# A change to a kernel

A Trainium2 kernel in Tile for eight cores. Each change is traced through the code before it is run; then its result is given, and at the end why.

## The inputs

From the reference program:

~~~python
kernel_name = 'mk_vit_tower_d1_tok_img768_r4_17e925'
~~~

The reference program's inputs, by name, type and shape, before any split over the cores:

~~~text
x: bfloat16 [64, 224, 224, 3]
L0_tok_W: bfloat16 [3840, 192]
L0_tok_b: bfloat16 [192]
L0_attn_w_attn: bfloat16 [192, 576]
L0_attn_b_attn: bfloat16 [576]
L0_attn_w_proj: bfloat16 [192, 192]
L0_attn_b_proj: bfloat16 [192]
L0_attn_rel_emb: bfloat16 [511, 16]
L0_ffn_Wqk: bfloat16 [192, 384]
L0_ffn_bqk: bfloat16 [384]
L0_ffn_Wv: bfloat16 [3, 192, 64]
L0_ffn_bv: bfloat16 [3, 64]
L0_ffn_conv_w: bfloat16 [64, 1, 3]
L0_ffn_conv_b: bfloat16 [64]
L0_ffn_glob: bfloat16 [4, 64]
L0_ffn_pos_bias: bfloat16 [64, 64]
L0_ffn_Wg1: bfloat16 [192, 32]
L0_ffn_bg1: bfloat16 [32]
L0_ffn_Wg2: bfloat16 [32, 3]
L0_ffn_bg2: bfloat16 [3]
L0_ffn_Wp: bfloat16 [192, 192]
L0_ffn_bp: bfloat16 [192]
~~~

## The kernel

This version passes the check below.

~~~python
from concourse import mybir
BF = mybir.dt.bfloat16
F32 = mybir.dt.float32
FR = mybir.dt.float32r
AF = mybir.ActivationFunctionType
OP = mybir.AluOpType
AX = mybir.AxisListType
def input_shard_spec():
    return {"x": (("core_a", "core_b", "hbm"), None, None, None)}
def kernel(tc, ins, outs):
    nc = tc.nc
    V, S, G, PE = nc.vector, nc.scalar, nc.gpsimd, nc.tensor
    x, out = ins["x"], outs[0]
    NP = 4
    with (
        tc.sbuf_pool(name="cst", bufs=1) as cst,
        tc.sbuf_pool(name="big", bufs=1) as big,
        tc.sbuf_pool(name="wk", bufs=2) as wk,
        tc.sbuf_pool(name="st2", bufs=1) as st2,
        tc.psum_pool(name="psS", bufs=3) as psS,
        tc.psum_pool(name="psY", bufs=1) as psY,
        tc.psum_pool(name="psF", bufs=2) as psF,
        tc.psum_pool(name="psP", bufs=2) as psP,
    ):
        cur = [None]
        turn = [0]
        def mmt(shape=(128, 512), dt=F32):
            turn[0] += 1
            pool = cur[0] or (psF, psP)[turn[0] % 2]
            return pool.tile(list(shape), dt, name="mm", tag="mm")
        st_cm = tc.sbuf_pool(name="st", bufs=1)
        st = st_cm.__enter__()
        Wt = st.tile([128, 2, 5, 576], BF, name="Wt")
        xs = [[st.tile([112, 8, 336], BF, name=f"xs{h}{q}") for q in range(2)] for h in range(2)]
        Wv_ = ins["L0_tok_W"].rearrange("(h p s c) d -> h p s (c d)", h=2, p=128, s=5)
        xv_ = x.rearrange("b (g h i) w c -> h (b g) i (w c)", h=2, i=8)
        nc.sync.dma_start(out=xs[0][0][:], in_=xv_[0][:, :, 0:336])
        nc.sync.dma_start(out=Wt[:, 0], in_=Wv_[0])
        nc.sync.dma_start(out=xs[0][1][:], in_=xv_[0][:, :, 336:672])
        nc.sync.dma_start(out=Wt[:, 1], in_=Wv_[1])
        nc.sync.dma_start(out=xs[1][0][:], in_=xv_[1][:, :, 0:336])
        nc.sync.dma_start(out=xs[1][1][:], in_=xv_[1][:, :, 336:672])
        def load192(name, src, cols, eng):
            r1 = cst.tile([128, cols], BF, name=name + "_r1")
            r2 = cst.tile([128, cols], BF, name=name + "_r2")
            eng.dma_start(out=r1[:], in_=src[0:128, :])
            eng.dma_start(out=r2[0:64, :], in_=src[128:192, :])
            eng.dma_start(out=r2[64:128, :], in_=src[128:192, :])
            return r1, r2
        rows = cst.tile([16, 192], BF, name="rows")
        G.memset(rows[:], 0.0)
        rel = cst.tile([98, 2, 16], BF, name="rel")
        G.memset(rel[:], 0.0)
        ident = cst.tile([128, 128], BF, name="ident")
        G.memset(ident[:], 1.0)
        G.affine_select(out=ident[:], in_=ident[:], pattern=[[1, 128]], compare_op=OP.is_equal, fill=0.0, base=0, channel_multiplier=-1)
        ba = ins["L0_attn_b_attn"].rearrange("(r c) -> r c", r=3)
        nc.sync.dma_start(out=rows[6:7, :], in_=ins["L0_tok_b"].rearrange("(r c) -> r c", r=1))
        nc.sync.dma_start(out=rows[0:3, :], in_=ba)
        watt1, watt2 = load192("watt", ins["L0_attn_w_attn"], 576, nc.sync)
        nc.sync.dma_start(out=rows[3:4, :], in_=ins["L0_attn_b_proj"].rearrange("(r c) -> r c", r=1))
        nc.sync.dma_start(out=rows[4:6, :], in_=ins["L0_ffn_bqk"].rearrange("(r c) -> r c", r=2))
        nc.sync.dma_start(out=rows[8:9, 0:64], in_=ins["L0_ffn_conv_b"].rearrange("(r c) -> r c", r=1))
        nc.sync.dma_start(out=rows[10:13, 0:64], in_=ins["L0_ffn_conv_w"].rearrange("d o j -> (o j) d"))
        re_ = ins["L0_attn_rel_emb"]
        nc.sync.dma_start(out=rel[1:98, 0, :], in_=re_[0:97, :])
        nc.sync.dma_start(out=rel[:, 1, :], in_=re_[97:195, :])
        wpr1, wpr2 = load192("wpr", ins["L0_attn_w_proj"], 192, nc.sync)
        wqk1, wqk2 = load192("wqk", ins["L0_ffn_Wqk"], 384, nc.sync)
        wv1 = cst.tile([128, 3, 64], BF, name="wv_r1")
        wv2 = cst.tile([128, 3, 64], BF, name="wv_r2")
        wvs = ins["L0_ffn_Wv"].rearrange("e c d -> c e d")
        nc.sync.dma_start(out=wv1[:], in_=wvs[0:128])
        nc.sync.dma_start(out=wv2[0:64], in_=wvs[128:192])
        nc.sync.dma_start(out=wv2[64:128], in_=wvs[128:192])
        wg1, wg2_ = load192("wg1", ins["L0_ffn_Wg1"], 32, nc.sync)
        wp1, wp2 = load192("wp", ins["L0_ffn_Wp"], 192, nc.sync)
        def loadb(name, src, n):
            t = cst.tile([98, n], BF, name=name)
            nc.sync.dma_start(out=t[:], in_=src.broadcast_to([98, n]))
            return t
        bg2r = loadb("bg2r", ins["L0_ffn_bg2"].rearrange("(r c) -> r c", r=1), 3)
        bg1r = loadb("bg1r", ins["L0_ffn_bg1"].rearrange("(r c) -> r c", r=1), 32)
        wg2r = loadb("wg2r", ins["L0_ffn_Wg2"].rearrange("(o j) e -> o (j e)", o=1), 96)
        brow = cst.tile([128, 2, 192], BF, name="brow")
        G.memset(brow[:], 0.0)
        nc.sync.dma_start(out=brow[0:1, 0], in_=ins["L0_ffn_bv"].rearrange("(o e) d -> o (e d)", o=1))
        nc.sync.dma_start(out=brow[0:1, 1], in_=ins["L0_ffn_bp"].rearrange("(r c) -> r c", r=1))
        msk = cst.tile([128, 4], F32, name="msk")
        mskh = cst.tile([128, 8], F32, name="mskh")
        V.tensor_reduce(out=mskh[:], in_=ident[:].rearrange("p (h d) -> p h d", d=16), axis=AX.X, op=OP.add)
        for i, d, e in ((2, 8, 0), (3, 8, 1)):
            V.tensor_reduce(out=msk[:, i:i + 1], in_=ident[:].rearrange("p (a e d) -> p a e d", e=2, d=d)[:, :, e, :], axis=AX.XY, op=OP.add)
        ones = cst.tile([128, 128], BF, name="ones")
        V.memset(ones[:], 1.0)
        onesA = cst.tile([128, 128], BF, name="onesA")
        V.memset(onesA[:], 0.0)
        V.memset(onesA[0:64, :], 1.0)
        onesAB = cst.tile([128, 2], BF, name="onesAB")
        V.memset(onesAB[:], 0.0)
        V.memset(onesAB[0:64, 0:1], 1.0)
        V.memset(onesAB[64:128, 1:2], 1.0)
        nhalf = cst.tile([98, 4], F32, name="nhalf")
        V.memset(nhalf[:], -0.5)
        zer = cst.tile([128, 192], BF, name="zer")
        V.memset(zer[:], 0.0)
        I1 = cst.tile([128, 192], FR, name="I1")
        I2A = cst.tile([128, 192], FR, name="I2A")
        I2B = cst.tile([128, 192], FR, name="I2B")
        for t in (I1, I2A, I2B):
            V.tensor_copy(t[:], zer[:])
        V.tensor_copy(I1[:, 0:128], ident[:])
        V.tensor_copy(I2A[0:64, 128:192], ident[0:64, 0:64])
        V.tensor_copy(I2B[64:128, 128:192], ident[64:128, 64:128])
        xT = st2.tile([128, 6, 8, 14, 14], BF, name="xT")
        n = 0
        def pixels(h):
            nonlocal n
            for q in range(2):
                xr = st.tile([112, 7, 384], BF, name="xr", bufs=2)
                rv = xr[:].rearrange("p g (i e) -> p g i e", i=8)
                sv = xs[h][q][:].rearrange("p i (g e) -> p g i e", g=7)
                V.tensor_copy(rv[:, 0:4], sv[:, 0:4])
                S.copy(rv[:, 4:7], sv[:, 4:7])
                for c in range(3):
                    tp = mmt((128, 7, 112), BF)
                    for g in range(7):
                        PE.transpose(tp[:, g, :], xr[:, g].rearrange("p (u c) -> p c u", c=3)[:, c], ident[0:112, 0:112])
                    dst = xT[:, h * 3 + c, :, 7 * q:7 * q + 7, :]
                    src = tp[:].rearrange("p g (b i) -> p b g i", b=8)
                    if n % 2 == 0:
                        V.tensor_copy(dst, src)
                    else:
                        S.copy(dst, src)
                    n += 1
        wM = [[st2.tile([128, 576], BF, name=f"wM{h}{i}") for i in range(2)] for h in range(2)]
        def crops(h):
            for c0 in (0, 288):
                pw = mmt()
                for s in range(5):
                    PE.matmul(pw[:, 0:288], lhsT=ident[:], rhs=Wt[:, h, s, c0:c0 + 288], start=s == 0, stop=s == 4)
                S.copy(wM[h][0][:, c0:c0 + 288], pw[:, 0:288])
                V.tensor_sub(wM[h][1][:, c0:c0 + 288], pw[:, 0:288], wM[h][0][:, c0:c0 + 288])
        pixels(0)
        crops(0)
        crops(1)
        pixels(1)
        xb = [[st.tile([128, 3, 8, 14], BF, name=f"xb{h}{i}") for i in range(2)] for h in range(2)]
        for h in range(2):
            for i in range(2):
                src = xT[:, 3 * h:3 * h + 3, :, 13 * i]
                if h == 0:
                    G.tensor_scalar(out=xb[h][i][:], in0=src, scalar1=msk[:, 2 + i:3 + i], scalar2=None, op0=OP.mult)
                elif i == 0:
                    S.activation(out=xb[h][i][:], in_=src, func=AF.Copy, scale=msk[:, 2 + i:3 + i])
                else:
                    V.tensor_scalar(out=xb[h][i][:], in0=src, scalar1=msk[:, 2 + i:3 + i], scalar2=None, op0=OP.mult)
        pb = mmt()
        PE.matmul(pb[:, 0:16], lhsT=rows[:, 0:128], rhs=ident[0:16, 0:16], start=True, stop=True)
        PE.matmul(pb[0:64, 16:32], lhsT=rows[:, 128:192], rhs=ident[0:16, 0:16], start=True, stop=True)
        PE.matmul(pb[64:128, 16:32], lhsT=rows[:, 128:192], rhs=ident[0:16, 0:16], start=True, stop=True)
        bc = cst.tile([128, 32], F32, name="bc")
        V.tensor_copy(bc[:], pb[:, 0:32])
        def bcol(i, t):
            return bc[:, 16 * t + i:16 * t + i + 1]
        def lost_sets():
            for h in range(2):
                er = 0 if h == 0 else 13
                rest = slice(1, 14) if h == 0 else slice(0, 13)
                allr = slice(0, 14)
                lost = (2, 4) if h == 0 else (1, 3)
                sets = [(h, Wt[:, h, s], allr) for s in lost]
                for i, s in enumerate((3, 4)):
                    sets.append((2, Wt[:, h, s], rest if s in lost else allr))
                for i, s in enumerate((1, 2)):
                    sets.append((3, Wt[:, h, s], rest if s in lost else allr))
                for c in range(3):
                    for i, (sd, w_, rr) in enumerate(sets):
                        xk = xT[:, 3 * h + c]
                        z = xk[:, :, rr, er] if sd < 2 else xb[h][sd - 2][:, c][:, :, rr]
                        yield sd, w_[:, 192 * c:192 * c + 192], rr, z, h == 0 and c == 0 and i == 0, h == 1 and c == 2 and i == 5
        Cs1 = cst.tile([128, 4, 8, 14], F32, name="Cs1")
        Cs2 = cst.tile([128, 4, 4, 14], F32, name="Cs2")
        def border():
            C1 = mmt()
            c1v = C1[:, 0:448].rearrange("p (s b t) -> p s b t", s=4, b=8)
            for sd, w_, rr, z, st_, sp_ in lost_sets():
                PE.matmul(c1v[:, sd, :, rr], lhsT=w_[:, 0:128], rhs=z, start=st_, stop=sp_, skip_group_check=True)
            V.tensor_copy(Cs1[:].rearrange("p a b c -> p (a b c)"), C1[:, 0:448])
            C2 = mmt()
            c2v = C2[:, 0:224].rearrange("p (s b t) -> p s b t", s=4, b=4)
            for sd, w_, rr, z, st_, sp_ in lost_sets():
                zp = z.rearrange("p (b two) t -> p two b t", two=2)
                for ab in range(2):
                    PE.matmul(c2v[64 * ab:64 * ab + 64, sd, :, rr], lhsT=w_[:, 128:192], rhs=zp[:, ab], start=st_, stop=sp_, skip_group_check=True)
            S.copy(Cs2[:].rearrange("p a b c -> p (a b c)"), C2[:, 0:224])
        hT = [big.tile([128, 588], FR, name=f"h_{p}") for p in range(NP)]
        def embed(p):
            h_ = hT[p]
            mats = [(k, i, wM[k // 3][i][:, 192 * (k % 3):192 * (k % 3) + 192]) for h in range(2) for i in range(2) for k in range(3 * h, 3 * h + 3)]
            I_ = mmt() if p > 1 else psS.tile([128, 512], F32, name="s")
            for n_, (k, i, w_) in enumerate(mats):
                PE.matmul(I_[:, 0:392], lhsT=w_[:, 0:128], rhs=xT[:, k, 2 * p:2 * p + 2], start=n_ == 0, stop=n_ == 11)
                if p > 0 and n_ % 3 == 2:
                    yield
            V.tensor_scalar(out=h_[:, 0:392].rearrange("p (b i j) -> p b i j", b=2, i=14), in0=I_[:, 0:392].rearrange("p (b j i) -> p b i j", b=2, i=14), scalar1=bcol(6, 0), scalar2=None, op0=OP.add)
            yield
            J_ = mmt() if p > 1 else (psS.tile([128, 512], F32, name="s") if p == 0 else psY.tile([128, 512], F32, name="ydt"))
            for n_, (k, i, w_) in enumerate(mats):
                for ab in range(2):
                    PE.matmul(J_[64 * ab:64 * ab + 64, 0:196], lhsT=w_[:, 128:192], rhs=xT[:, k, 2 * p + ab], start=n_ == 0, stop=n_ == 11)
            S.activation(out=h_[:, 392:588].rearrange("p (i j) -> p i j", i=14), in_=J_[:, 0:196].rearrange("p (j i) -> p i j", i=14), func=AF.Identity, bias=bcol(6, 1))
            if p == 0:
                yield
            hv1 = h_[:, 0:392].rearrange("p (b i j) -> p b i j", b=2, i=14)
            hv2 = h_[:, 392:588].rearrange("p (i j) -> p i j", i=14)
            for s in range(4):
                for hv, cs in ((hv1, Cs1[:, s, 2 * p:2 * p + 2]), (hv2, Cs2[:, s, p])):
                    a = hv[..., 13 * s, :] if s < 2 else hv[..., 13 * (s - 2)]
                    (V if p == 0 else G).tensor_sub(a, a, cs)
            yield
        def make(name, r1, r2, cols, center):
            k1 = cst.tile([128, cols], BF, name=name + "_k1") if center else r1
            kA = cst.tile([128, cols], BF, name=name + "_kA")
            kB = cst.tile([128, cols], BF, name=name + "_kB")
            G.memset(kA[64:128, :], 0.0)
            G.memset(kB[0:64, :], 0.0)
            if not center:
                G.tensor_copy(kA[0:64, :], r2[0:64])
                G.tensor_copy(kB[64:128, :], r2[64:128])
                return k1, kA, kB
            for c0 in range(0, cols, 288):
                c1 = min(cols, c0 + 288)
                w = c1 - c0
                pm = mmt()
                PE.matmul(pm[:, 0:w], lhsT=ones[:], rhs=r1[:, c0:c1], start=True, stop=False)
                PE.matmul(pm[:, 0:w], lhsT=onesA[:], rhs=r2[:, c0:c1], start=False, stop=True)
                V.scalar_tensor_tensor(out=k1[:, c0:c1], in0=pm[:, 0:w], scalar=-1.0 / 192, in1=r1[:, c0:c1], op0=OP.mult, op1=OP.add)
                V.scalar_tensor_tensor(out=kA[0:64, c0:c1], in0=pm[0:64, 0:w], scalar=-1.0 / 192, in1=r2[0:64, c0:c1], op0=OP.mult, op1=OP.add)
                V.scalar_tensor_tensor(out=kB[64:128, c0:c1], in0=pm[64:128, 0:w], scalar=-1.0 / 192, in1=r2[64:128, c0:c1], op0=OP.mult, op1=OP.add)
            return k1, kA, kB
        def second(name, W, c0):
            k1, kA, kB = W
            t = cst.tile([128, 3, 128], BF, name=name + "_P")
            cs = slice(c0 + 128, c0 + 192)
            G.memset(t[:], 0.0)
            G.tensor_copy(t[:, 0, 0:64], k1[:, cs])
            G.tensor_copy(t[:, 1, 64:128], k1[:, cs])
            G.tensor_copy(t[0:64, 2, 0:64], kA[0:64, cs])
            G.tensor_copy(t[64:128, 2, 64:128], kB[64:128, cs])
            return t
        Watt = make("watt", watt1[:], watt2[:], 576, True)
        Pq, Pk = second("aq", Watt, 0), second("ak", Watt, 192)
        rel8 = cst.tile([98, 2, 8, 16], BF, name="rel8")
        for hf in range(2):
            V.tensor_copy(rel8[:, hf], rel[:, hf:hf + 1, :].broadcast_to([98, 8, 16]))
        pr = mmt()
        for hf in range(2):
            PE.matmul(pr[:, 98 * hf:98 * hf + 98], lhsT=rel8[:, hf].rearrange("p a b -> p (a b)"), rhs=ident[0:98, 0:98], start=True, stop=True)
        relT = cst.tile([128, 2, 196], F32, name="relT")
        for t in range(2):
            V.tensor_scalar(out=relT[:, t], in0=pr[:, 0:196], scalar1=bcol(1, t), scalar2=None, op0=OP.add)
        e0 = embed(0)
        next(e0)
        next(e0)
        border()
        next(e0)
        vaug = [cst.tile([98, 2, 12, 17], BF, name=f"vaug{i}") for i in range(4)]
        vaf = [cst.tile([98, 2, 3, 65], BF, name=f"vaf{i}") for i in range(4)]
        for t in vaug:
            G.memset(t[:, :, :, 16], 1.0)
        for t in vaf:
            G.memset(t[:, :, :, 64], 1.0)
        ra = cst.tile([98, 8, 24], F32, name="ra")
        rf = cst.tile([98, 8, 6], F32, name="rf")
        def lin(W, P, c0, r1, r2, p1, p2):
            k1, kA, kB = W
            PE.matmul(p1, lhsT=k1[:, c0:c0 + 128], rhs=r1, start=True, stop=False)
            PE.matmul(p1[:, 0], lhsT=kA[:, c0:c0 + 128], rhs=r2, start=False, stop=False)
            PE.matmul(p1[:, 1], lhsT=kB[:, c0:c0 + 128], rhs=r2, start=False, stop=True)
            PE.matmul(p2, lhsT=P[:, 0], rhs=r1[:, 0], start=True, stop=False)
            PE.matmul(p2, lhsT=P[:, 1], rhs=r1[:, 1], start=False, stop=False)
            PE.matmul(p2, lhsT=P[:, 2], rhs=r2, start=False, stop=True)
        def v1v(t):
            return t[:, 0:392].rearrange("p (b t) -> p b t", b=2)
        def square(h, name):
            sqc[0] += 1
            sq = sql[sqc[0] % len(sql)]
            S.activation(out=sq[:, 0:588], in_=h[:], func=AF.Square)
            return sq
        sql = [cst.tile([128, 618], BF, name=f"sq{i}") for i in range(3)]
        sqc = [0]
        onesF = cst.tile([128, 2], FR, name="onesF")
        onesFAB = cst.tile([128, 2, 2], FR, name="onesFAB")
        V.tensor_copy(onesF[:], ones[:, 0:2])
        for i in range(2):
            V.tensor_copy(onesFAB[:, :, i], onesAB[:])
        for t in sql:
            G.memset(t[:, 588:618], 0.0)
        def token_sums(o, src, w, wAB, n):
            for f in range(2):
                for b in range(2):
                    PE.matmul(o[:, 2 * f + b], lhsT=src[:, 196 * b + 98 * f:196 * b + 98 * f + n], rhs=w, start=True, stop=False)
                    PE.matmul(o[:, 2 * f + b], lhsT=src[:, 392 + 98 * f:392 + 98 * f + n], rhs=wAB[:, b], start=False, stop=True)
        def rstd_of(s1, s2):
            m = wk.tile([98, 4], F32, name="lm")
            e = wk.tile([98, 4], F32, name="le")
            r = wk.tile([98, 4], F32, name="lr")
            rb = wk.tile([98, 4, 64], BF, name="lrb")
            V.tensor_scalar(out=m[:], in0=s1, scalar1=1.0 / 192, scalar2=None, op0=OP.mult)
            V.tensor_scalar(out=e[:], in0=s2, scalar1=1.0 / 192, scalar2=1e-5, op0=OP.mult, op1=OP.add)
            V.tensor_mul(m[:], m[:], m[:])
            V.tensor_sub(e[:], e[:], m[:])
            G.tensor_tensor(out=r[:], in0=e[:], in1=nhalf[:], op=OP.pow)
            V.tensor_copy(rb[:], r[:].rearrange("p (t o) -> p t o", o=1).broadcast_to([98, 4, 64]))
            return r, rb
        def normalise(h, rb, name):
            p1, p2 = mmt(), mmt()
            for f in range(2):
                for b in range(2):
                    PE.matmul(p1[:, 196 * b + 98 * f:196 * b + 98 * f + 98], lhsT=rb[:, 2 * f + b, 0:1].broadcast_to([98, 128]), rhs=ident[0:98, 0:98], start=True, stop=True)
                PE.matmul(p2[:, 98 * f:98 * f + 98], lhsT=rb[:, 2 * f:2 * f + 2].rearrange("p a b -> p (a b)"), rhs=ident[0:98, 0:98], start=True, stop=True)
            n = wk.tile([128, 588], BF, name=name)
            V.tensor_mul(n[:, 0:392], h[:, 0:392], p1[:, 0:392])
            V.tensor_mul(n[:, 392:588], h[:, 392:588], p2[:, 0:196])
            return n[:, 0:392].rearrange("p (b t) -> p b t", b=2), n[:, 392:588]
        ptl = [[cst.tile([98, 422], BF, name=f"pt{i}_{k}") for i in range(n)] for k, n in enumerate((7, 5, 5))]
        ptc = [0, 0, 0]
        kal = [cst.tile([128, 618], BF, name=f"ka{i}") for i in range(2)]
        fkl = [cst.tile([128, 618], BF, name=f"fk{i}") for i in range(2)]
        for t in ptl[0] + ptl[1] + ptl[2]:
            G.memset(t[:, 196:422], 0.0)
        for t in kal + fkl:
            G.memset(t[:, 588:618], 0.0)
        qfl = [cst.tile([128, 6, 196], BF, name=f"qf{i}") for i in range(2)]
        for t in qfl:
            G.memset(t[0:64, 2:4], 0.0)
            G.memset(t[0:64, 5], 0.0)
            G.memset(t[64:128, 0:2], 0.0)
            G.memset(t[64:128, 4], 0.0)
        def probs(mms, diag, n, scale, kind=0):
            s = psS.tile([128, 512], F32, name="s")
            for c0, k, q in mms:
                w = 1
                for z in q.shape[1:]:
                    w *= z
                PE.matmul(s[:, c0:c0 + w], lhsT=k, rhs=q, start=True, stop=True)
            ptc[kind] += 1
            pt = ptl[kind][ptc[kind] % len(ptl[kind])]
            S.activation(out=pt[:, 0:n], in_=s[0:98, 0:n], func=AF.Exp, scale=scale)
            d = pt[:, 0:n].rearrange("p (z t) -> p z t", t=98)[:, 0::diag]
            G.affine_select(out=d, in_=d, pattern=[[0, n // 98 // diag], [1, 98]], compare_op=OP.is_ge, fill=0.0, base=0, channel_multiplier=-1)
            return pt
        def pv(yd, i, pa, ca, pb, cb, va):
            PE.matmul(yd[:, 0, i], lhsT=pa[:, ca:ca + 128], rhs=va[:, 0, i], start=True, stop=True)
            PE.matmul(yd[:, 1, i], lhsT=pa[:, ca + 98:ca + 226], rhs=va[:, 0, i], start=True, stop=False)
            PE.matmul(yd[:, 1, i], lhsT=pb[:, cb:cb + 128], rhs=va[:, 1, i], start=False, stop=True)
        def to_features(tk, name):
            tp = mmt((128, 588), BF)
            for i in range(3):
                for f in range(2):
                    PE.transpose(tp[:, 196 * i + 98 * f:196 * i + 98 * f + 98], tk[:, f, 128 * i:128 * i + 128], ident[0:98, 0:98])
            y = wk.tile([128, 588], BF, name=name)
            S.copy(y[:], tp[:])
            return y[:, 0:392].rearrange("p (b t) -> p b t", b=2), y[:, 392:588]
        def scale_tokens(tk, b, ydh, rr, d):
            nh = 192 // d
            yv = ydh.rearrange("p (f h) d -> p f h d", f=2)
            rv = rr.rearrange("p (f h o) -> p f h o", f=2, o=1)
            for h0, h1, o in ((0, 128 // d, 128 * b), (128 // d, nh, 256 + 64 * b)):
                V.tensor_mul(
                    tk[:, :, o:o + (h1 - h0) * d].rearrange("p f (h d) -> p f h d", d=d),
                    yv[:, :, h0:h1, 0:d],
                    rv[:, :, h0:h1].broadcast_to([98, 2, h1 - h0, d]),
                )
        st_a = {}
        def pre(p):
            h = hT[p]
            sq = square(h, "sq")
            ps = mmt()
            s1 = ps[0:98, 0:8].rearrange("p (t o) -> p t o", o=2)
            s2 = ps[:, 8:12].rearrange("p (t o) -> p t o", o=1)
            token_sums(s1, h, onesF[:], onesFAB[:], 98)
            token_sums(s2, sq, ones[:, 0:1], onesAB[:].rearrange("p (a o) -> p a o", o=1), 128)
            r, rb = rstd_of(s1[:, :, 0], s2[0:98, :, 0])
            yield
            n1, n2 = normalise(h, rb, "n")
            yield
            pq1, pq2 = mmt(), mmt()
            lin(Watt, Pq, 0, n1, n2, v1v(pq1), pq2[:, 0:196])
            qs = wk.tile([128, 588], BF, name="qs")
            S.activation(out=qs[:, 0:392], in_=pq1[:, 0:392], func=AF.Identity, bias=bcol(0, 0))
            S.activation(out=qs[:, 392:588], in_=pq2[:, 0:196], func=AF.Identity, bias=bcol(0, 1))
            pk1, pk2 = mmt(), mmt()
            lin(Watt, Pk, 192, n1, n2, v1v(pk1), pk2[:, 0:196])
            k = kal[p % 2]
            V.tensor_add(k[:, 0:392].rearrange("p (b t) -> p b t", b=2), v1v(pk1), relT[:, 0:1].broadcast_to([128, 2, 196]))
            V.tensor_add(k[:, 392:588], pk2[:, 0:196], relT[:, 1])
            yield
            Q1 = wk.tile([128, 8, 2, 196], BF, name="Q1")
            Q2 = wk.tile([128, 8, 196], BF, name="Q2")
            for i in range(8):
                V.tensor_scalar(out=Q1[:, i].rearrange("p b t -> p (b t)"), in0=qs[:, 0:392], scalar1=mskh[:, i:i + 1], scalar2=None, op0=OP.mult)
            for i in range(8):
                V.tensor_scalar(out=Q2[:, i], in0=qs[:, 392:588], scalar1=mskh[:, i:i + 1], scalar2=None, op0=OP.mult)
            yield
            for b in range(2):
                pvv = mmt()
                for hf in range(2):
                    o = pvv[0:98, 192 * hf:192 * hf + 192]
                    ts = slice(98 * hf, 98 * hf + 98)
                    PE.matmul(o, lhsT=n1[:, b, ts], rhs=Watt[0][:, 384:576], start=True, stop=False)
                    PE.matmul(o, lhsT=n2[:, ts], rhs=Watt[1 + b][:, 384:576], start=False, stop=True)
                va = vaug[2 * (p % 2) + b]
                S.copy(va[:].rearrange("p f h d -> p (f h) d")[:, :, 0:16], pvv[0:98, 0:384].rearrange("p (g d) -> p g d", d=16))
                yield
            st_a[p] = (Q1, Q2, k)
        st_g = {}
        def attention1(p):
            h = hT[p]
            Q1, Q2, k = st_a[p]
            tk = wk.tile([98, 2, 384], BF, name="yt")
            for b in range(2):
                va = vaug[2 * (p % 2) + b]
                ydt = psY.tile([128, 512], F32, name="ydt")
                yd = ydt[:, 0:408].rearrange("p (f h d) -> p f h d", f=2, h=12)
                for g in range(3):
                    Q = Q1[:, 4 * g:4 * g + 4, b] if g < 2 else Q2[:, 4 * b:4 * b + 4]
                    o = 196 * b if g < 2 else 392
                    pa = [probs([(0, k[:, o:o + 128], Q[:, 2 * i:2 * i + 2])], 2, 392, 0.25) for i in range(2)]
                    pb = probs([(0, k[:, o + 98:o + 226], Q[:, :, 98:196])], 1, 392, 0.25)
                    for i in range(4):
                        pv(yd, 4 * g + i, pa[i // 2], 196 * (i % 2), pb, 98 * i, va)
                    yield
                rr = ra[:, 2 * p + b]
                ydh = ydt[0:98, 0:408].rearrange("p (g d) -> p g d", d=17)
                V.reciprocal(rr, ydh[:, :, 16])
                scale_tokens(tk, b, ydh, rr, 16)
                yield
            st_y[p] = tk
        st_y = {}
        def project(p):
            h = hT[p]
            y1, y2 = to_features(st_y[p], "yT")
            pr1, pr2 = mmt(), mmt()
            lin(Wpr, Ppr, 0, y1, y2, v1v(pr1), pr2[:, 0:196])
            g = wk.tile([128, 588], FR, name="g")
            V.scalar_tensor_tensor(out=g[:, 0:392], in0=pr1[:, 0:392], scalar=bpj[:, 0:1], in1=h[:, 0:392], op0=OP.add, op1=OP.add)
            V.scalar_tensor_tensor(out=g[:, 392:588], in0=pr2[:, 0:196], scalar=bpj[:, 1:2], in1=h[:, 392:588], op0=OP.add, op1=OP.add)
            st_g[p] = g
            yield
        def gate(a):
            pz = wk.tile([98, 4, 3, 33], F32, name="gp")
            V.tensor_scalar(out=a[:], in0=a[:], scalar1=0.0, scalar2=None, op0=OP.max)
            V.tensor_tensor(out=pz[:], in0=a[:].rearrange("p t (o j) -> p t o j", o=1).broadcast_to([98, 4, 3, 33]), in1=wg2x[:].rearrange("p (o e) j -> p o e j", o=1).broadcast_to([98, 4, 3, 33]), op=OP.mult)
            L = wk.tile([98, 4, 3], F32, name="L")
            V.tensor_reduce(out=L[:].rearrange("p t e -> p (t e)"), in_=pz[:].rearrange("p t e j -> p (t e) j"), axis=AX.X, op=OP.add)
            m = wk.tile([98, 4], F32, name="gm")
            z = wk.tile([98, 4], F32, name="gz")
            mb = lambda z: z[:].rearrange("p (t o) -> p t o", o=1).broadcast_to([98, 4, 3])
            g = wk.tile([98, 4, 3], F32, name="gg")
            V.tensor_reduce(out=m[:], in_=L[:], axis=AX.X, op=OP.max)
            V.tensor_sub(g[:], L[:], mb(m))
            S.activation(out=g[:], in_=g[:], func=AF.Exp)
            V.tensor_reduce(out=z[:], in_=g[:], axis=AX.X, op=OP.add)
            V.reciprocal(z[:], z[:])
            V.tensor_mul(g[:], g[:], mb(z))
            w = wk.tile([98, 4, 3], F32, name="gw")
            V.tensor_sub(w[:], g[:], mb(z))
            S.activation(out=w[:], in_=w[:], func=AF.Exp)
            kp = wk.tile([98, 4, 3], F32, name="gk")
            t = wk.tile([98, 4, 1], F32, name="gt")
            V.tensor_tensor(out=t[:], in0=g[:, :, 0:1], in1=g[:, :, 1:2], op=OP.min)
            V.tensor_tensor(out=kp[:, :, 2:3], in0=g[:, :, 2:3], in1=t[:], op=OP.is_gt)
            V.tensor_tensor(out=t[:], in0=g[:, :, 1:2], in1=g[:, :, 0:1], op=OP.is_le)
            V.tensor_mul(t[:], t[:], kp[:, :, 2:3])
            V.tensor_scalar(out=kp[:, :, 1:2], in0=t[:], scalar1=-1.0, scalar2=1.0, op0=OP.mult, op1=OP.add)
            V.scalar_tensor_tensor(out=kp[:, :, 0:1], in0=t[:], scalar=1.0, in1=kp[:, :, 2:3], op0=OP.add, op1=OP.subtract)
            V.tensor_mul(w[:], w[:], kp[:])
            V.tensor_reduce(out=m[:], in_=w[:], axis=AX.X, op=OP.add)
            V.reciprocal(m[:], m[:])
            V.tensor_mul(w[:], w[:], mb(m))
            return w
        def ffn(p, cc):
            yield from project(p)
            g = st_g[p]
            sq = square(g, "sqf")
            ph = mmt()
            hid = ph[0:98, 0:136].rearrange("p (t o) -> p t o", o=34)
            s2 = ph[:, 136:140].rearrange("p (t o) -> p t o", o=1)
            token_sums(hid, g, Wg[:], WgAB, 98)
            token_sums(s2, sq, ones[:, 0:1], onesAB[:].rearrange("p (a o) -> p a o", o=1), 128)
            r, rb = rstd_of(hid[:, :, 32], s2[0:98, :, 0])
            ga = gal[p % 2]
            V.tensor_mul(ga[:, :, 0:32], hid[:, :, 0:32], r[:].rearrange("p (t o) -> p t o", o=1).broadcast_to([98, 4, 32]))
            V.tensor_add(ga[:, :, 0:32], ga[:, :, 0:32], bg1v)
            yield
            n1, n2 = normalise(g, rb, "nf")
            yield
            pq1, pq2 = mmt(), mmt()
            lin(Wqk, Pfq, 0, n1, n2, v1v(pq1), pq2[:, 0:196])
            qf = qfl[p % 2]
            qr = wk.tile([64, 2, 196], BF, name="qr")
            V.tensor_scalar(out=qr[:].rearrange("p b t -> p (b t)"), in0=pq1[0:64, 0:392], scalar1=bc[0:64, 4:5], scalar2=None, op0=OP.add)
            V.tensor_scalar(out=qf[64:128, 2:4].rearrange("p b t -> p (b t)"), in0=pq1[64:128, 0:392], scalar1=bc[64:128, 4:5], scalar2=None, op0=OP.add)
            S.activation(out=qf[0:64, 4], in_=pq2[0:64, 0:196], func=AF.Identity, bias=bc[0:64, 20:21])
            S.activation(out=qf[64:128, 5], in_=pq2[64:128, 0:196], func=AF.Identity, bias=bc[64:128, 20:21])
            q0 = wk.tile([64, 2, 196], F32, name="q0")
            ctap = lambda j: bc[0:64, 10 + j:11 + j]
            G.tensor_scalar(out=q0[:], in0=qr[:], scalar1=ctap(1), scalar2=bc[0:64, 8:9], op0=OP.mult, op1=OP.add)
            V.scalar_tensor_tensor(out=q0[:, :, 1:196], in0=qr[:, :, 0:195], scalar=ctap(0), in1=q0[:, :, 1:196], op0=OP.mult, op1=OP.add)
            V.scalar_tensor_tensor(out=qf[0:64, 0:2, 0:195], in0=qr[:, :, 1:196], scalar=ctap(2), in1=q0[:, :, 0:195], op0=OP.mult, op1=OP.add)
            G.tensor_copy(qf[0:64, 0:2, 195], q0[:, :, 195])
            yield
            pk1, pk2 = mmt(), mmt()
            lin(Wqk, Pfk, 192, n1, n2, v1v(pk1), pk2[:, 0:196])
            k = fkl[p % 2]
            V.tensor_scalar(out=k[:, 0:392], in0=pk1[:, 0:392], scalar1=bcol(5, 0), scalar2=None, op0=OP.add)
            S.activation(out=k[:, 392:588], in_=pk2[:, 0:196], func=AF.Identity, bias=bcol(5, 1))
            yield
            vv = []
            for b in range(2):
                pvv = mmt()
                for hf in range(2):
                    o = pvv[0:98, 192 * hf:192 * hf + 192]
                    ts = slice(98 * hf, 98 * hf + 98)
                    PE.matmul(o, lhsT=n1[:, b, ts], rhs=Wv[0][:], start=True, stop=False)
                    PE.matmul(o, lhsT=n2[:, ts], rhs=Wv[1 + b][:], start=False, stop=False)
                    PE.matmul(o, lhsT=ones[:, 0:98], rhs=brow[:, 0], start=False, stop=True)
                va = vaf[2 * (p % 2) + b]
                S.copy(va[:].rearrange("p f e d -> p (f e) d")[:, :, 0:64], pvv[0:98, 0:384].rearrange("p (g d) -> p g d", d=64))
                vv.append(va)
                yield
            we = gate(ga)
            wev = we[:].rearrange("p (f b) e -> p f b e", b=2)
            yield
            tk = wk.tile([98, 2, 384], BF, name="ct")
            q01 = qf[:, 0:4].rearrange("p (e b) t -> p e b t", b=2)
            pa = [probs([(0, k[:, 196 * b:196 * b + 128], q01[:, :, b])], 2, 392, 0.125, 1 + p % 2) for b in range(2)]
            pb = probs([(196 * b, k[:, 196 * b + 98:196 * b + 226], q01[:, :, b, 98:196]) for b in range(2)], 1, 392, 0.125, 1 + p % 2)
            yield
            pa2 = probs([(0, k[:, 392:520], qf[:, 4:6])], 2, 392, 0.125, 1 + p % 2)
            pb2 = probs([(0, k[:, 490:618], qf[:, 4:6, 98:196])], 1, 196, 0.125, 1 + p % 2)
            yield
            gt = wk.tile([98, 2, 384], F32, name="gt_")
            for b in range(2):
                pt_ = mmt()
                for par in range(2):
                    o = pt_[0:98, 192 * par:192 * par + 192]
                    PE.matmul(o, lhsT=g[:, 196 * b + par:196 * b + 196:2], rhs=I1[:], start=True, stop=False)
                    PE.matmul(o, lhsT=g[:, 392 + par:588:2], rhs=(I2A, I2B)[b][:], start=False, stop=False)
                    PE.matmul(o, lhsT=ones[:, 0:98], rhs=brow[:, 1], start=False, stop=True)
                S.copy(gt[:, b], pt_[0:98, 0:384])
            yield
            for b in range(2):
                ydt = mmt()
                yd = ydt[:, 0:390].rearrange("p (f e d) -> p f e d", f=2, e=3)
                for e in range(2):
                    pv(yd, e, pa[b], 196 * e, pb, 196 * b + 98 * e, vv[b])
                pv(yd, 2, pa2, 196 * b, pb2, 98 * b, vv[b])
                yield
                rr = rf[:, 2 * p + b]
                ydh = ydt[0:98, 0:390].rearrange("p (g d) -> p g d", d=65)
                V.reciprocal(rr, ydh[:, :, 64])
                wr = wk.tile([98, 6], F32, name=f"wr{b}")
                V.tensor_mul(wr[:].rearrange("p (f e) -> p f e", e=3), rr.rearrange("p (f e) -> p f e", e=3), wev[:, :, b])
                scale_tokens(tk, b, ydh, wr[:], 64)
                yield
            c1, c2 = to_features(tk, "cT")
            yield
            ob = big.tile([98, 2, 384], BF, name=f"ob{p}")
            for b in range(2):
                po = mmt()
                for par in range(2):
                    o = po[0:98, 192 * par:192 * par + 192]
                    ts = slice(par, 196, 2)
                    PE.matmul(o, lhsT=c1[:, b, ts], rhs=Wp[0][:], start=True, stop=False)
                    PE.matmul(o, lhsT=c2[:, ts], rhs=Wp[1 + b][:], start=False, stop=True)
                V.tensor_add(ob[:, b], po[0:98, 0:384], gt[:, b])
                if p == NP - 1:
                    send(cc, p, b, ob[:, b])
                yield
            if p < NP - 1:
                send(cc, p, 0, ob[:].rearrange("p b d -> p (b d)"))
            yield
        def send(cc, p, b0, src):
            r = recv[p + b0]
            sem = cc.sems[p + b0]
            cc.remote_dma_broadcast_einops(r[:], src, remote_sem=sem, repeat="R p f -> S p R f")
            cc.wait_inc(sem, 16, acquire=[r[:]])
            for b in range(src.shape[1] // 384):
                nc.sync.dma_start(out=o_[p, b0 + b], in_=r[:, :, b * 384:(b + 1) * 384])
        def weave(*gens):
            live = [[g, n, 0, pool] for g, n, pool in gens]
            while live:
                e = min(live, key=lambda e: (e[2] + 0.5) / e[1])
                cur[0] = e[3]
                try:
                    next(e[0])
                    e[2] += 1
                except StopIteration:
                    live.remove(e)
                cur[0] = None
        def part(g, n):
            for _ in range(n):
                next(g)
                yield
        def chain(*gens):
            for g in gens:
                yield from g
        def drain(g):
            for _ in g:
                pass
        p0 = pre(0)
        next(p0)
        e1 = embed(1)
        for _ in range(6):
            next(e1)
        drain(p0)
        Wpr = make("wpr", wpr1[:], wpr2[:], 192, False)
        Ppr = second("pr", Wpr, 0)
        bvb = cst.tile([128, 2], BF, name="bvb")
        V.tensor_copy(bvb[:, 0:1], bcol(2, 0))
        V.tensor_copy(bvb[:, 1:2], bcol(2, 1))
        pbp = mmt()
        PE.matmul(pbp[:, 0:1], lhsT=Wpr[0][:, 0:128], rhs=bvb[:, 0:1], start=True, stop=False)
        PE.matmul(pbp[:, 0:1], lhsT=Wpr[1][:, 0:128], rhs=bvb[:, 1:2], start=False, stop=True)
        pbq = mmt()
        for r in (0, 64):
            PE.matmul(pbq[r:r + 64, 0:1], lhsT=Wpr[0][:, 128:192], rhs=bvb[:, 0:1], start=True, stop=False)
            PE.matmul(pbq[r:r + 64, 0:1], lhsT=Wpr[1][:, 128:192], rhs=bvb[:, 1:2], start=False, stop=True)
        bpj = cst.tile([128, 2], F32, name="bpj")
        V.tensor_add(bpj[:, 0:1], pbp[:, 0:1], bcol(3, 0))
        V.tensor_add(bpj[:, 1:2], pbq[:, 0:1], bcol(3, 1))
        def ffn_weights():
            nonlocal Wqk, Wv, Wp, Wg, WgAB, Pfq, Pfk
            Wqk = make("wqk", wqk1[:], wqk2[:], 384, True)
            Pfq, Pfk = second("fq", Wqk, 0), second("fk", Wqk, 192)
            yield
            pm = mmt()
            PE.matmul(pm[:, 0:32], lhsT=ones[:], rhs=wg1[:], start=True, stop=False)
            PE.matmul(pm[:, 0:32], lhsT=onesA[:], rhs=wg2_[:], start=False, stop=True)
            Wg = cst.tile([128, 34], FR, name="Wg")
            WgAB = cst.tile([128, 2, 34], FR, name="WgAB")
            V.tensor_copy(Wg[:, 32:34], ones[:, 0:2])
            V.tensor_copy(WgAB[:].rearrange("p a b -> p (a b)"), zer[:, 0:68])
            V.tensor_copy(WgAB[0:64, 0, 32:34], ones[0:64, 0:2])
            V.tensor_copy(WgAB[64:128, 1, 32:34], ones[64:128, 0:2])
            V.scalar_tensor_tensor(out=Wg[:, 0:32], in0=pm[:, 0:32], scalar=-1.0 / 192, in1=wg1[:], op0=OP.mult, op1=OP.add)
            V.scalar_tensor_tensor(out=WgAB[0:64, 0, 0:32], in0=pm[0:64, 0:32], scalar=-1.0 / 192, in1=wg2_[0:64], op0=OP.mult, op1=OP.add)
            V.scalar_tensor_tensor(out=WgAB[64:128, 1, 0:32], in0=pm[64:128, 0:32], scalar=-1.0 / 192, in1=wg2_[64:128], op0=OP.mult, op1=OP.add)
            yield
            Wv = make("wv", wv1[:].rearrange("p e d -> p (e d)"), wv2[:].rearrange("p e d -> p (e d)"), 192, True)
            yield
            Wp = make("wp", wp1[:], wp2[:], 192, False)
            yield
        Wqk = Wv = Wp = Wg = WgAB = Pfq = Pfk = None
        bg1v = bg1r[:].rearrange("p (o e) -> p o e", o=1).broadcast_to([98, 4, 32])
        wg2x = cst.tile([98, 3, 33], F32, name="wg2x")
        G.tensor_copy(wg2x[:, :, 0:32], wg2r[:].rearrange("p (j e) -> p e j", e=3))
        G.tensor_copy(wg2x[:, :, 32], bg2r[:])
        gal = [cst.tile([98, 4, 33], F32, name=f"ga{i}") for i in range(2)]
        for t in gal:
            G.memset(t[:, :, 32], 1.0)
        st_cm.__exit__(None, None, None)
        rc_cm = tc.sbuf_pool(name="rc", bufs=1, reuse_waits="tile")
        rc = rc_cm.__enter__()
        recv = [rc.tile([98, 8, 384 if i > 2 else 768], BF, name=f"recv{i}") for i in range(NP + 1)]
        o_ = out.rearrange("(r j b) (p h) d -> j b p r (h d)", r=8, j=NP, h=2)
        with tc.collective(replica_groups=[list(range(8))], shared_outs=[r[:] for r in recv], sems=NP + 1) as cc:
            f = [ffn(p, cc) for p in range(NP)]
            weave((attention1(0), 8, psF), (chain(e1, pre(1)), 7, psP), (ffn_weights(), 4, psF), (embed(2), 6, psF))
            weave((attention1(1), 8, psF), (part(f[0], 8), 8, psF), (pre(2), 6, psP), (embed(3), 6, psP))
            weave((attention1(2), 8, psF), (f[0], 11, psF), (part(f[1], 8), 8, psP), (pre(3), 6, psP))
            weave((attention1(3), 8, psF), (f[1], 11, psF), (part(f[2], 8), 8, psP))
            weave((f[3], 19, psF), (f[2], 18, psP))
        rc_cm.__exit__(None, None, None)
~~~

## The check

Each version is built for the chip and then run in the instruction-level simulator with its race detector on. The run must end, and the outputs must be finite and agree with the reference within bounds. A version can fail by a data race, a semaphore race, a deadlock, NaN or inf, wrong values, a read of memory that it has not written, or a refusal by the build. The simulator fills memory that was never written with NaN and refuses most reads of bytes that still belong to an earlier tile. Tile gives a tile its slot at its first write; tiles of one tag take their slots in the order in which the code first writes them, while other ready work may be reordered; a deadlock over slots is found when the kernel is built.

## Change 1, to the kernel above

~~~diff
--- before.py
+++ after.py
@@ -87,9 +87,7 @@
         nc.sync.dma_start(out=brow[0:1, 0], in_=ins["L0_ffn_bv"].rearrange("(o e) d -> o (e d)", o=1))
         nc.sync.dma_start(out=brow[0:1, 1], in_=ins["L0_ffn_bp"].rearrange("(r c) -> r c", r=1))
         msk = cst.tile([128, 4], F32, name="msk")
-        mskh = cst.tile([128, 8], F32, name="mskh")
-        V.tensor_reduce(out=mskh[:], in_=ident[:].rearrange("p (h d) -> p h d", d=16), axis=AX.X, op=OP.add)
-        for i, d, e in ((2, 8, 0), (3, 8, 1)):
+        for i, d, e in ((0, 16, 0), (1, 16, 1), (2, 8, 0), (3, 8, 1)):
             V.tensor_reduce(out=msk[:, i:i + 1], in_=ident[:].rearrange("p (a e d) -> p a e d", e=2, d=d)[:, :, e, :], axis=AX.XY, op=OP.add)
         ones = cst.tile([128, 128], BF, name="ones")
         V.memset(ones[:], 1.0)
@@ -163,6 +161,10 @@
         V.tensor_copy(bc[:], pb[:, 0:32])
         def bcol(i, t):
             return bc[:, 16 * t + i:16 * t + i + 1]
+        bqm = cst.tile([128, 2, 2], F32, name="bqm")
+        for t in range(2):
+            for e in range(2):
+                V.tensor_mul(bqm[:, t, e:e + 1], bcol(0, t), msk[:, e:e + 1])
         def lost_sets():
             for h in range(2):
                 er = 0 if h == 0 else 13
@@ -388,21 +390,20 @@
             yield
             pq1, pq2 = mmt(), mmt()
             lin(Watt, Pq, 0, n1, n2, v1v(pq1), pq2[:, 0:196])
-            qs = wk.tile([128, 588], BF, name="qs")
-            S.activation(out=qs[:, 0:392], in_=pq1[:, 0:392], func=AF.Identity, bias=bcol(0, 0))
-            S.activation(out=qs[:, 392:588], in_=pq2[:, 0:196], func=AF.Identity, bias=bcol(0, 1))
+            Q1 = wk.tile([128, 2, 2, 196], BF, name="Q1")
+            Q2 = wk.tile([128, 2, 196], BF, name="Q2")
+            for e in range(2):
+                q_ = Q1[:, e].rearrange("p b t -> p (b t)")
+                if e:
+                    V.tensor_scalar(out=q_, in0=pq1[:, 0:392], scalar1=bcol(0, 0), scalar2=msk[:, e:e + 1], op0=OP.add, op1=OP.mult)
+                else:
+                    S.activation(out=q_, in_=pq1[:, 0:392], func=AF.Identity, bias=bqm[:, 0, e:e + 1], scale=msk[:, e:e + 1])
+                S.activation(out=Q2[:, e], in_=pq2[:, 0:196], func=AF.Identity, bias=bqm[:, 1, e:e + 1], scale=msk[:, e:e + 1])
             pk1, pk2 = mmt(), mmt()
             lin(Watt, Pk, 192, n1, n2, v1v(pk1), pk2[:, 0:196])
             k = kal[p % 2]
             V.tensor_add(k[:, 0:392].rearrange("p (b t) -> p b t", b=2), v1v(pk1), relT[:, 0:1].broadcast_to([128, 2, 196]))
             V.tensor_add(k[:, 392:588], pk2[:, 0:196], relT[:, 1])
-            yield
-            Q1 = wk.tile([128, 8, 2, 196], BF, name="Q1")
-            Q2 = wk.tile([128, 8, 196], BF, name="Q2")
-            for i in range(8):
-                V.tensor_scalar(out=Q1[:, i].rearrange("p b t -> p (b t)"), in0=qs[:, 0:392], scalar1=mskh[:, i:i + 1], scalar2=None, op0=OP.mult)
-            for i in range(8):
-                V.tensor_scalar(out=Q2[:, i], in0=qs[:, 392:588], scalar1=mskh[:, i:i + 1], scalar2=None, op0=OP.mult)
             yield
             for b in range(2):
                 pvv = mmt()
@@ -425,10 +426,11 @@
                 ydt = psY.tile([128, 512], F32, name="ydt")
                 yd = ydt[:, 0:408].rearrange("p (f h d) -> p f h d", f=2, h=12)
                 for g in range(3):
-                    Q = Q1[:, 4 * g:4 * g + 4, b] if g < 2 else Q2[:, 4 * b:4 * b + 4]
                     o = 196 * b if g < 2 else 392
-                    pa = [probs([(0, k[:, o:o + 128], Q[:, 2 * i:2 * i + 2])], 2, 392, 0.25) for i in range(2)]
-                    pb = probs([(0, k[:, o + 98:o + 226], Q[:, :, 98:196])], 1, 392, 0.25)
+                    rows_ = [slice(r, r + 32) for i in range(2) for r in [32 * (2 * g + i) if g < 2 else 64 * b + 32 * i]]
+                    qh = [Q1[r, :, b] if g < 2 else Q2[r] for r in rows_]
+                    pa = [probs([(0, k[r, o:o + 128], q)], 2, 392, 0.25) for r, q in zip(rows_, qh)]
+                    pb = probs([(196 * i, k[rows_[i], o + 98:o + 226], qh[i][:, :, 98:196]) for i in range(2)], 1, 392, 0.25)
                     for i in range(4):
                         pv(yd, 4 * g + i, pa[i // 2], 196 * (i % 2), pb, 98 * i, va)
                     yield
~~~

### Trace

1. The diff, hunk by hunk.
   - Masks: `mskh` [128, 8] goes. `msk` columns 0 and 1 are now filled, with d=16 and e=0 and 1.
   - New `bqm` [128, 2, 2] F32 in `cst`, written by four `V.tensor_mul` from `bcol(0, t)` and `msk`.
   - `pre`: `qs` goes. `Q1` shrinks to [128, 2, 2, 196] and `Q2` to [128, 2, 196]. Both are written straight from `pq1` and `pq2`. One `yield` goes.
   - `attention1`: the score matmuls take 32-row slices of `k`, `Q1` and `Q2`. `pb` becomes two matmuls, at columns 0 and 196 of one `psS` tile.

2. Masks. `ident` viewed as "p (a e d)" with e=2, d=16 gives a=4. The sum over a and d for e=0 is 1 where p mod 32 < 16; for e=1 it is 1 on the other half. The slice `[:, :, e, :]` is reduced over XY exactly as for d=8. Columns 2 and 3 keep their meaning for `xb`. The only readers of `mskh` were the two removed loops, so no stale name is left.

3. `bqm`. `bc` is copied from `pb` on the line before `bcol` is defined, and `msk` is written earlier. All four [128, 1] columns of `bqm` are written before `pre(0)` runs. The operands are SBUF F32 and start at partition 0. Nothing unwritten is read.

4. `Q1` and `Q2` values. For e=0 the activation gives `msk*pq1 + bcol*msk`, which is `(pq1+bcol)*msk`. For e=1 the vector op does add and then mult, the same value. `Q2` takes the same form with `bqm[:, 1, e]`. Scale and bias as [128, 1] pointers are legal on ScalarE. Every element is written: e=0 and 1, columns 0 to 391 for `Q1` and 0 to 195 for `Q2`. ScalarE and VectorE both read the `pq1` bank; they belong to one tile, and the tracker orders pairs of different engines on one bank. That closes it.

5. Slots. `pre` now writes `Q1` and `Q2` before `pk1` and `pk2` are taken. `pq1` and `pq2` are released by these reads, which depend on finished matmuls. Tag "mm" has two buffers per pool, and four are used in order as before. The removed `yield` only alters the weave: the weights 7 and 6 set a ratio, a generator that ends early is removed by `StopIteration`, and `drain(p0)` counts nothing. No `next` count lands on `pre` beyond the first. `st_a[1]` is set before the first `weave` ends. SBUF use shrinks.

6. Head indexing, g=0, b=0. `rows_` is 0:32 and 32:64. `Q1[0:32, :, 0]` is [32, 2, 196], width 392. Head i uses `pa[i // 2]` at 196*(i%2), which is row group i//2 with half e=i%2: heads 0, 1, 2, 3. For g=1 the rows are 64:96 and 96:128, heads 4 to 7. For g=2, b=1 the rows are 64:96 and 96:128 of the packed second part, heads 8 to 11. Contracting 32 rows with half of them masked leaves one 16-wide head.

7. `pb` columns. The entry for i=0 fills 0:196 and the one for i=1 fills 196:392, each as e times 98. `pv` reads 98*i, with i=2*group+e. These agree. The key slice `k[rows_[i], o+98:o+226]` ends at 618 for o=392, within the zeroed pad. All 128 output partitions are written. Values are right if the matmuls execute one at a time. Each has start=True and stop=True, and the bits that the second clears belong to a group already closed, so accumulation is not at risk.

8. Legality of the slices. The row starts are 0, 32, 64 and 96, and `lhsT` and `rhs` share each start. These are legal tile positions.

9. Does any row-tile pair share a bank? `pa` calls `probs` once per group, so each row tile gets its own `psS` tile. A [128, 512] F32 tile is exactly one 2 KiB bank, and two live tiles never share one. A reused slot waits for its readers, so those pairs are apart.

10. Now `pb`. `probs` takes one `s = psS.tile([128, 512], F32, name="s")`, then loops `PE.matmul(s[:, c0:c0 + w], lhsT=k, rhs=q, start=True, stop=True)`. For g=0 the first is K=32 at rows 0:32 into `s[:, 0:196]` and the second is K=32 at rows 32:64 into `s[:, 196:392]`. Both cover all four quadrants of one bank, from row tiles 0 and 32. Does anything hold the second until the first ends? Both are TensorE instructions on one queue, with no other engine and no wait between them. The Trainium skill, under TensorE (Matmul & The Clock Gate), says that matmuls on different row groups run concurrently, starting about 4 ns apart. With 196 columns each, the overlap is nearly the whole stream.

11. Do disjoint columns save it? The Trainium skill's PSUM page says that different row tiles cannot access one PSUM bank at the same time, that software must keep them apart, and that two such writes of one tiling mode into one bank × quadrant raise the collision error at four or more fp32 columns. Here there are 196, so disjoint columns do not help. Tile gives two TensorE instructions queue order only, which does not cover row tiles.

12. Was this pattern present before? The old `pb` was one matmul over all 128 partitions. The old multi-matmul banks use K=98, 112, 128 or 16 rows, all starting at partition 0; the FFN's two-part `pb` contracts 128 rows. None pairs separate row tiles, so the conflict is new. It recurs for g=1 (rows 64 and 96) and for g=2 (rows 0 and 32 with b=0, 64 and 96 with b=1).

13. Weighing. Arithmetic, shapes, initialisation and slots hold. The one fault is the `pb` pair: different row tiles writing one bank back to back, unordered. It would be met at the first g of `attention1(0)`, on any schedule that leaves the two adjacent, and no wait exists even if other matmuls come between. The race detector is expected to report a PSUM bank conflict before any output is compared.

Verdict before the run: it fails with a data race (chance of passing: 7 in 100).

### Result

The version failed with a data race.

~~~text
concourse.bass_interp.WorkerRaceCondition: Worker process crashed during simulation: 1 (exit code 1), 2 (exit code 1), 3 (exit code 1), 4 (exit code 1), 5 (exit code 1), 6 (exit code 1), 7 (exit code 1), 8 (exit code 1)
Worker 1 raised bass_rust.PsumBankConflict: PSUM bank conflict (core 0): PE WRITE(s_853) and the earlier PE WRITE(s_853) both use PSUM bank 1, partitions 0-31, and nothing orders them: the earlier instruction is PE instruction #680 and engine PE is only synchronized with PE instructions through #646. PSUM collision: two Tensor Engine matmuls from different row tiles (stationary operands at SBUF partitions 0 and 32, tiling mode 32x128) write the same PSUM bank quadrant (partitions 0-127 and 0-127) without ordering. The PE array runs different row tiles of one tiling mode concurrently; on trn2 t [cut]
Prior Instruction I-854 :  PE Matmult out=[dt.float32@s_853_set:[[512, 128], [1, 196]]] in=[dt.bfloat16@Q1_770_set+98:[[784, 32], [392, 2], [1, 98]], dt.bfloat16@ka0_640_set+98:[[618, 32], [1, 128]]] start_tensor_calc=True stop_tensor_calc=True tile_size=(32, 128) tile_position=(0, 0) ldweights=False  layer=timed_kernel
Current Instruction I-855 :  PE Matmult out=[dt.float32@s_853_set+196:[[512, 128], [1, 196]]] in=[dt.bfloat16@Q1_770_set+25186:[[784, 32], [392, 2], [1, 98]], dt.bfloat16@ka0_640_set+19874:[[618, 32], [1, 128]]] start_tensor_calc=True stop_tensor_calc=True tile_size=(32, 128) tile_position=(32, 0) ldweights=False  update:S[PE_88]+=2 layer=timed_kernel
Prior Instruction Traceback:
File "kernel.py", line 674, in kernel
weave((attention1(0), 8, psF), (chain(e1, pre(1)), 7, psP), (ffn_weights(), 4, psF), (embed(2), 6, psF))
File "kernel.py", line 601, in weave
next(e[0])
File "kernel.py", line 433, in attention1
pb = probs([(196 * i, k[rows_[i], o + 98:o 
~~~

## Trying a fix

Step 10 found this fault: I-854 and I-855 are the two `pb` matmuls, at rows 0 and 32, both writing `s_853` in PSUM bank 1. A repair must give each row tile its own `psS` tile; all three values of `g` share the line.

~~~diff
--- before.py
+++ after.py
@@ -431,7 +431,7 @@
                     qh = [Q1[r, :, b] if g < 2 else Q2[r] for r in rows_]
                     pa = [probs([(0, k[r, o:o + 128], q)], 2, 392, 0.25) for r, q in zip(rows_, qh)]
-                    pb = probs([(196 * i, k[rows_[i], o + 98:o + 226], qh[i][:, :, 98:196]) for i in range(2)], 1, 392, 0.25)
+                    pb = [probs([(0, k[r, o + 98:o + 226], q[:, :, 98:196])], 1, 196, 0.25) for r, q in zip(rows_, qh)]
                     for i in range(4):
-                        pv(yd, 4 * g + i, pa[i // 2], 196 * (i % 2), pb, 98 * i, va)
+                        pv(yd, 4 * g + i, pa[i // 2], 196 * (i % 2), pb[i // 2], 98 * (i % 2), va)
                     yield
                 rr = ra[:, 2 * p + b]
~~~

Each `probs` call in `attention1` now makes one matmul in its own bank, and a reused bank waits for its `Exp`. Each group takes four of the seven `ptl[0]` tiles instead of three, all live at once, which fits. `pv` reads at most column 226, beyond 196 zeroed or stale finite values that reach only unread output rows. No PSUM or SBUF is added. What remains is a fault the early stop hid, such as another row-tile pair; none shows in the code. Chance of passing: 89 in 100.

The patched version passed the check.

The pass confirms that the head slices and values agree with the reference and that no row-tile pair conflicts for any `g`; the patched version was not run on a chip. The patch cures the fault: each `pb` matmul of `attention1` has its own bank, so nothing need order them. It gives up the shared tile: each group takes a fourth `psS` tile and a fourth `ptl[0]` tile, with one more `Exp` and `affine_select`. All of the change's hunks stay, with only the `pb` and `pv` lines of the last one rewritten. Separate `psS` tiles are one repair and not the only one, as "must" suggested: an ordering between the two matmuls would also do. The bound of column 226 given for `pv` holds for its reads of `pb`; its reads of `pa` still go up to column 422, inside the tile.

## Why change 1 failed

The deciding rule is in the Trainium skill's PSUM page: two TensorE writes from different row tiles of one tiling mode may not meet in one bank and quadrant unordered, even at disjoint columns. Before the change, `pb` was one matmul over all 128 partitions, so it had no second row tile. A chip would be harmed too: the page measured error 1004 for such pairs at four or more fp32 columns. This kernel was not run on a chip.

The trace in hindsight. The forecast was right. Step 10 decided it, by following both entries of `pb` into one `psS` tile, and step 11 closed the one escape, disjoint columns. The result settles step 13's forecast of place: the pair reported is the first one, in `attention1(0)` in the first `weave`. It also bears out step 10's claim that nothing orders the two writes. The failing run stopped there, before the recurrences that step 12 lists and before any output was compared. The patched version ran to the end with agreeing outputs, which bears out the head indexing of step 6 and the separate `psS` tiles that step 9 relies on for `pa`. The shared column layout of `pb` in step 7 was not compared, since the patch splits it.

To carry over. When a change cuts a matmul's contraction into partition slices at 0, 32, 64 or 96, list which slices write the same PSUM tile. Two different row tiles of one tiling mode in one bank quadrant need an ordering between them, even when their columns are disjoint; otherwise give each its own bank.
